# A change to a kernel

A Trainium2 kernel in raw Bass. Each change is traced through the code before it is run; then its result is given, and at the end why.

## The inputs

From the reference program:

~~~python
kernel_name = 'mk_xattn_ffn_d1_seqx_r8_5e642c'
~~~

The reference program's inputs, by name, type and shape:

~~~text
x: float32 [1, 1024, 128]
ctx_1024: float32 [1, 6404, 128]
mask_BxS2_bk0: bool [1, 6404]
L0_xattn_qn_w: float32 [128]
L0_xattn_qn_b: float32 [128]
L0_xattn_cn_w: float32 [128]
L0_xattn_cn_b: float32 [128]
L0_xattn_Wq: float32 [128, 128]
L0_xattn_bq: float32 [128]
L0_xattn_Wk: float32 [128, 128]
L0_xattn_bk: float32 [128]
L0_xattn_Wv: float32 [128, 128]
L0_xattn_bv: float32 [128]
L0_xattn_Wo: float32 [128, 128]
L0_xattn_bo: float32 [128]
L0_ffn_norm_scale: float32 [128]
L0_ffn_w_router: float32 [8, 128]
L0_ffn_w_up: float32 [8, 512, 128]
L0_ffn_w_down: float32 [8, 128, 256]
~~~

## The kernel

This version passes the check below. Parts that the changes do not touch are left out, as marked.

~~~python
from contextlib import ExitStack
import numpy as np
import concourse.bass as bass
from concourse import mybir
from concourse.alu_op_type import AluOpType as ALU
F32 = mybir.dt.float32
BF16 = mybir.dt.bfloat16
I32 = mybir.dt.int32
U8 = mybir.dt.uint8
U32 = mybir.dt.uint32
ACT = mybir.ActivationFunctionType
AX_X = mybir.AxisListType.X
P = 128
QUERIES, KEYS, DIM, HEADS = 1024, 6404, 128, 16
HEAD = DIM // HEADS
SCALE = HEAD ** -0.5
EXPERTS, HIDDEN = 8, 256
EPS_LN, EPS_RMS = 1e-5, 1e-6
BANK = 512
QT = QUERIES // P
QC = QUERIES // BANK
CHUNKS = -(-KEYS // BANK)
KT = CHUNKS * 4
ATT_T = -(-KEYS // P)
ATT_K = ATT_T * P
STEP_T = 3
STEPS = ATT_T // STEP_T
PAIRS = HEADS // 2
UNITS = 4
# ... lines 30 to 32 left out
PARTS = 3
VW = HEAD + 1
ROW_MASK, ROW_SHIFT = 96, 97
# ... lines 36 to 40 left out
C_IDENT, C_BLOCK, C_IOTA = 0, P, P + HEADS
C_W = C_IOTA + EXPERTS
W_Q, W_K, W_V, W_O, W_R = 0, DIM, 2 * DIM, 3 * DIM, 4 * DIM
W_W = W_R + EXPERTS
COLS = ["qn_w", "qn_b", "cn_w", "cn_b", "bq", "bk", "bv", "ns"]
def build(nc, x, ctx, mask, consts, weights, cols, bo, w_up, w_down, out, gap_limit=GAP_LIMIT):
    kparts_dram = nc.dram_tensor("kparts_dram", [PARTS, DIM, KT * P], BF16).ap()
    qparts_dram = nc.dram_tensor("qparts_dram", [PARTS, DIM, QUERIES], BF16).ap()
    attn_dram = nc.dram_tensor("attn_dram", [HEADS + 2, VW, QUERIES], F32).ap()
    with ExitStack() as es:
        def sb(name, shape, dt=F32):
            return es.enter_context(nc.sbuf_tensor(name, shape, dt))
        def sem(name):
            return es.enter_context(nc.semaphore(name))
        banks = es.enter_context(nc.psum_tensor("banks", [P, 8, BANK], F32))
        con = sb("con", [P, C_W])
        wts = sb("wts", [P, W_W])
        col = sb("col", [P, len(COLS)])
        bo_b = sb("bo_b", [P, DIM])
        x_in = sb("x_in", [P, QT, DIM])
        ctx_in = sb("ctx_in", [P, KT, DIM])
        wdown = sb("wdown", [P, EXPERTS + 1, 2, DIM])
        v_all = sb("v_all", [P, KT, HEADS, VW])
        kaug = sb("kaug", [P, 2, 2, ATT_K], BF16)
        qaug = sb("qaug", [P, HEADS, QUERIES], BF16)
        probs = sb("probs", [P, STEP_T * UNITS * BANK])
        v_step = sb("v_step", [P, STEP_T, 2, VW])
        z = sb("z", [P, 2, 4, P])
# ... lines 69 to 76 stand in the diff
        st6 = sb("st6", [P, KT, 6])
        mean = sb("mean", [P, KT])
# ... lines 79 to 84 stand in the diff
        mask_row = sb("mask_row", [KT, P], BF16)
        flag = sb("flag", [1, 2], I32)
        free = ctx_in[:].rearrange("p t d -> p (t d)")
        shift, shift_rest = free[0:HEADS, 0:QUERIES], free[0:HEADS, QUERIES:2 * QUERIES]
# ... lines 89 to 98 stand in the diff
        def late_view(k):
            return late[:, k * QUERIES:(k + 1) * QUERIES]
        den_b, attn_raw, attnT, x1, zf, acc, xs, xnT, hT_all, sg_all = (late_view(k) for k in range(10))
        tiles = lambda v: v.rearrange("p (t d) -> p t d", d=DIM)
        hT = [late_view(8).rearrange("p (j n) -> p j n", j=2), late_view(10).rearrange("p (j n) -> p j n", j=2)]
        sg = sg_all.rearrange("p (b n) -> p b n", b=2)
        sc8 = sb("sc8", [P, QT, 8])
        top8 = sb("top8", [P, QT, 8])
        idx8 = sb("idx8", [P, QT, 8], U32)
        idxf = sb("idxf", [P, QT, 2])
        wt2 = sb("wt2", [P, QT, 4])
        pick = sb("pick", [P, 2, QT, EXPERTS])
        gate = sb("gate", [P, QT, EXPERTS + 1])
        def W(at, n=DIM):
            return wts[:, at:at + n]
        def C(name):
            i = COLS.index(name)
            return col[:, i:i + 1]
        ident = con[:, C_IDENT:C_IDENT + P]
        block = con[:, C_BLOCK:C_BLOCK + HEADS]
        iota8 = con[:, C_IOTA:C_IOTA + EXPERTS]
        eps_ln, eps_rms = small[:, 0:1], small[:, 1:2]
# ... lines 121 to 126 left out
        vchain = sem("vchain")
        pchain = sem("pchain")
# ... lines 129 to 132 left out
        qn_ready = sem("qn_ready")
        q_projected = sem("q_projected")
        q_ready = sem("q_ready")
        qpart_ready = sem("qpart_ready")
# ... lines 137 to 142 stand in the diff
        projected = sem("projected")
# ... lines 144 to 150 stand in the diff
        mask_summed = sem("mask_summed")
        mask_ready = sem("mask_ready")
# ... lines 153 to 158 stand in the diff
        max_keys_loaded = sem("max_keys_loaded")
        max_scores_ready = sem("max_scores_ready")
        max_taken = sem("max_taken")
# ... lines 162 to 167 stand in the diff
        keys_loaded = [sem(f"keys_loaded{s}") for s in range(2)]
        pair_started = sem("pair_started")
        scores_ready = sem("scores_ready")
        probs_ready = sem("probs_ready")
# ... lines 172 to 179 stand in the diff
        squares_ready = sem("squares_ready")
        xs_ready = sem("xs_ready")
        xs_turned = sem("xs_turned")
        xn_ready = sem("xn_ready")
# ... lines 184 to 189 left out
        silu_ready = sem("silu_ready")
        h_ready = sem("h_ready")
        down_ready = sem("down_ready")
        acc_done = sem("acc_done")
# ... lines 194 to 205 stand in the diff
        def passed(i):
            return i + 1
        def through(i):
            return i + 1 + LEAD
        blk = es.enter_context(nc.Block())
        @blk.sync
        def _(sp):
            for b in range(2):
                sp.sem_inc(kparts_stored[b], 16)
            sp.dma_start(x_in[:], dram_tiles(x)).then_inc(x_loaded, 16)
            for dst, src in ((con[:], consts), (wts[:], weights), (col[:], cols),
                             (bo_b[:], bo.partition_broadcast(P))):
                sp.dma_start(dst, src).then_inc(small_loaded, 16)
            sp.dma_start(mask_u8[:], mask).then_inc(mask_loaded, 16)
            ct = dram_tiles(ctx)
            for g in range(STAT_GROUPS):
                sp.dma_start(ctx_in[:, g * STAT_T:(g + 1) * STAT_T, :],
                             ct[:, g * STAT_T:(g + 1) * STAT_T, :]).then_inc(ctx_loaded[g], 16)
            sp.wait_ge(qpart_ready, 3)
            sp.dma_start(qparts_dram.rearrange("a f n -> f a n"), qpart).then_inc(qparts_stored, 16)
            sp.wait_ge(qparts_stored, 16)
            sp.wait_ge(qaug_zeroed, 2)
            for a in range(PARTS):
                for b in range(PARTS):
# ... lines 230 to 253 stand in the diff
            sp.wait_ge(flag_ready, 1)
            bounded = sp.value_load(flag[0:1, 0:1], min_val=0, max_val=1)
            with sp.If(bounded == 0):
                with sp.Fori(0, PAIRS) as pair:
                    sp.wait_ge(max_pair_done, pair + 1)
# ... lines 259 to 273 stand in the diff
            store_sums(0, 0)
            with sp.Fori(0, PAIRS // 2 - 1) as j:
                store_sums(2 * j + 1, 1)
                reload_keys(2 * j + 2, 0)
                store_sums(2 * j + 2, 0)
                reload_keys(2 * j + 3, 1)
# ... lines 280 to 289 stand in the diff
                    sp.dma_start(wup[:, s, :], w_up[2 * j + s]).then_inc(wup_loaded[s], 16)
            for half in range(2):
                sp.wait_ge(acc_done, half + 1)
                n = slice(half * 4, half * 4 + 4)
                sp.dma_start(dram_tiles(out)[:, n, :], tiles(acc)[:, n, :]).then_inc(out_stored, 16)
# ... lines 295 to 321 stand in the diff
            act.sem_inc(evacuated, LEAD)
            act.wait_ge(consts_set, 2)
            for n in range(2):
                act.wait_ge(var_ready, n + 1)
                nc.scalar.activation(sd[:, 0:QT], tmp[:, 0, 0:QT], ACT.Sqrt, bias=eps_ln, scale=1.0 / DIM)\
                  .then_inc(sd_ready, 1)
            act.wait_ge(small_loaded, 64)
            for c in range(QC):
                act.wait_ge(zq_turned, c + 1)
                nc.scalar.activation(nT[:, c, :], banks[:, c, :], ACT.Identity, bias=C("qn_b"), scale=C("qn_w"))\
                  .then_inc(qn_ready, 1)
            for c in range(QC):
                act.wait_ge(q_projected, c + 1)
                nc.scalar.activation(qT[:, c * BANK:(c + 1) * BANK], banks[:, 2 + c, :], ACT.Identity, bias=C("bq"))\
                  .then_inc(q_ready, 1)
            for g in range(STAT_GROUPS):
                act.wait_ge(var_ready, 3 + g)
                s = slice(g * STAT_T, (g + 1) * STAT_T)
                nc.scalar.activation(sd[:, s], tmp[:, 0, s], ACT.Sqrt, bias=eps_ln, scale=1.0 / DIM)\
                  .then_inc(sd_ready, 1)
            def affine(i, b):
                act.wait_ge(turned, through(i))
                act.wait_ge(projected, passed(i))
                nc.scalar.activation(nT[:, b, :], banks[:, b, :], ACT.Identity, bias=C("cn_b"), scale=C("cn_w"))\
# ... lines 346 to 352 stand in the diff
                  .then_inc(part1_ready, 1)
                nc.scalar.activation(v_all[:, bass.ds(4 * i, 4), :, 0:HEAD],
                                     banks[:, 4 + b, :].rearrange("p (t h d) -> p t h d", t=4, d=HEAD),
                                     ACT.Copy).then_inc(evacuated, 1)
            affine(0, 0)
            with act.Fori(0, BODY_CHUNKS // 2) as j:
# ... lines 359 to 361 left out
            evacuate(BODY_CHUNKS, BODY_CHUNKS // 2, 0)
            act.preload_act_table(ACT.Exp)
            with act.Fori(0, PAIRS * STEPS) as it:
                for g in range(GROUPS):
                    s = GROUP * (g % 2)
                    act.wait_ge(scores_ready, GROUPS * it + g + 1)
                    nc.scalar.activation(probs[:, g * GW:(g + 1) * GW].rearrange("p (b n) -> p b n", n=BANK),
                                         banks[:, s:s + GROUP, :], ACT.Exp, scale=SCALE).then_inc(probs_ready, 1)
            act.wait_ge(var_ready, 3 + STAT_GROUPS)
            nc.scalar.activation(sd[:, 0:QT], tmp[:, 0, 0:QT], ACT.Sqrt, bias=eps_ln, scale=1.0 / DIM)\
              .then_inc(sd_ready, 1)
            act.wait_ge(squares_ready, 1)
            nc.scalar.activation(sd[:, QT:2 * QT], tmp[:, 2, 0:QT], ACT.Sqrt, bias=eps_rms, scale=1.0 / DIM)\
              .then_inc(sd_ready, 1)
            for c in range(QC):
                act.wait_ge(xs_turned, c + 1)
                nc.scalar.activation(xnT[:, c * BANK:(c + 1) * BANK], banks[:, 2 + c, :], ACT.Copy, scale=C("ns"))\
# ... lines 379 to 382 left out
            with act.Fori(0, 2 * EXPERTS) as r:
                for u in range(2):
                    act.wait_ge(up_gate_ready, 2 * r + u + 1)
# ... lines 386 to 401 stand in the diff
                nc.vector.tensor_tensor(tmp[:, 0, s], ve, vo, ALU.add)
                nc.vector.tensor_tensor(tmp[:, 1, s], me, mo, ALU.add)
                chain(nc.vector.tensor_tensor(tmp[:, 2, s], me, mo, ALU.subtract))
                nc.vector.tensor_scalar(mean[:, s], tmp[:, 1, s], 0.5, None, ALU.mult)
                chain(nc.vector.scalar_tensor_tensor(tmp[:, 3, s], tmp[:, 2, s], DIM / 4.0, tmp[:, 2, s],
                                                     ALU.mult, ALU.mult))
                nc.vector.tensor_tensor(tmp[:, 0, s], tmp[:, 0, s], tmp[:, 3, s], ALU.add).then_inc(var_ready, 1)
            def x_stats(src):
                for t in range(QT):
                    ins = nc.vector.bn_stats(st6[:, t, :], src[:, t, :])
                chain(ins)
                moments(0, QT)
            def normed(src, dst, done=None, each=None):
                for t in range(QT):
                    ins = nc.vector.tensor_scalar(dst[:, t, :], src[:, t, :], mean[:, t:t + 1], rstd[:, t:t + 1],
                                                  ALU.subtract, ALU.mult)
                    if each is not None and t % 4 == 3:
                        ins.then_inc(each, 1)
                return ins
# ... lines 421 to 428 left out
            chain(nc.vector.reciprocal(rstd[:, 0:QT], sd[:, 0:QT]))
            normed(zq, tiles(q_pos), each=zq_ready)
            dve.wait_ge(mask_loaded, 16)
            chain(nc.vector.tensor_copy(mask_f, mask_u8[:]))
            chain(nc.vector.tensor_reduce(small[0:KT, 2:3], mask_f, AX_X, ALU.add))
            nc.vector.memset(kmax[:], -3e38)
            nc.vector.memset(kmin[:], 3e38)
            nc.vector.memset(small[:, 3:4], 1.0).then_inc(mask_counted, 1)
            dve.wait_ge(mask_summed, 1)
            chain(nc.vector.tensor_scalar(small[0:1, 4:5], banks[0:1, 7, 0:1], KT * P - 0.5, None, ALU.is_lt))
            chain(nc.vector.tensor_tensor(mask_f[0:1, 0:1], mask_f[0:1, 0:1], small[0:1, 4:5], ALU.mult))
            nc.vector.tensor_scalar(mask_row[:], mask_f, MASKED, None, ALU.mult).then_inc(mask_ready, 1)
            for g in range(STAT_GROUPS):
                dve.wait_ge(ctx_loaded[g], 16)
                for t in range(g * STAT_T, (g + 1) * STAT_T):
                    ins = nc.vector.bn_stats(st6[:, t, :], ctx_in[:, t, :])
                chain(ins)
                moments(g * STAT_T, STAT_T)
# ... lines 447 to 470 stand in the diff
            chain(nc.vector.tensor_copy(qpart[:, 0, :], qT))
            chain(nc.vector.tensor_tensor(q_rest, qT, qpart[:, 0, :], ALU.subtract))
            chain(nc.vector.tensor_copy(qpart[:, 1, :], q_rest))
# ... lines 474 to 500 stand in the diff
                dve.sem_inc(max_taken, 1)
                dve.sem_inc(max_found, 1)
                with dve.Fori(0, HEADS) as h:
                    with dve.Fori(0, QT) as t:
                        for lot in range(3):
                            k = 3 * (QT * h + t) + lot
                            dve.wait_ge(max_scores_ready, k + 1)
                            dve.wait_ge(max_found, QT * h + t + 1)
                            src = banks[:, 0:6, :] if lot < 2 else banks[:, 0, 0:ATT_K - 12 * BANK]
                            nc.vector.tensor_reduce(small[:, 10 + lot:11 + lot], src,
                                                    mybir.AxisListType.XY if lot < 2 else AX_X, ALU.max)\
                              .then_inc(max_taken, 1)
                        dve.wait_ge(max_taken, 3 * (QT * h + t) + 4)
# ... lines 514 to 556 stand in the diff
                                              banks[:, c, :].rearrange("p (t d) -> p t d", d=DIM),
                                              x_in[:, 4 * c:4 * c + 4, :], ALU.add)
# ... lines 559 to 569 stand in the diff
                ins = nc.vector.tensor_scalar(tiles(xs)[:, t, :], tiles(zf)[:, t, :], rstd[:, QT + t:QT + t + 1],
# ... lines 571 to 578 stand in the diff
                ins = nc.vector.max(top8[:, t, :], sc8[:, t, :])
            chain(ins)
            nc.vector.tensor_tensor(wt2[:, :, 0], top8[:, :, 1], top8[:, :, 0], ALU.subtract).then_inc(top_ready, 1)
            for t in range(QT):
# ... lines 583 to 586 left out
            chain(nc.vector.tensor_scalar(wt2[:, :, 2], wt2[:, :, 1], 1.0, None, ALU.add))
            chain(nc.vector.reciprocal(wt2[:, :, 2], wt2[:, :, 2]))
            nc.vector.tensor_tensor(wt2[:, :, 3], wt2[:, :, 1], wt2[:, :, 2], ALU.mult)
            every = [P, QT, EXPERTS]
            for k in range(2):
                chain(nc.vector.tensor_tensor(pick[:, k, :, :], iota8.unsqueeze(1).to_broadcast(every),
# ... lines 593 to 599 stand in the diff
                dve.wait_ge(silu_ready, 2 * r + u + 1)
                nc.vector.tensor_tensor(hT[half][:, u, :], banks[:, 2 * u, :], sg[:, u, :], ALU.mult)\
                  .then_inc(h_ready, 1)
            def add_expert(r, half, expert):
                dve.wait_ge(down_ready, r + 1)
                for t in range(4):
                    k = 4 * half + t
                    ins = nc.vector.scalar_tensor_tensor(
                        tiles(acc)[:, k, :], banks[:, 4 + half, t * DIM:(t + 1) * DIM], gate[:, k, bass.ds(expert, 1)],
                        tiles(acc)[:, k, :], ALU.mult, ALU.add)
# ... lines 610 to 615 left out
            nc.vector.memset(small[0:1, 9:10], 0.0).then_inc(acc_done, 1)
            add_expert(2 * EXPERTS, 1, EXPERTS).then_inc(acc_done, 1)
        @blk.tensor
        def _(pe):
            pe.sem_inc(turned, LEAD)
            pe.sem_inc(projected, LEAD)
            pe.wait_ge(small_loaded, 64)
            def turn(dst, src, done):
                for t in range(4):
                    ins = nc.tensor.transpose(dst[:, t * P:(t + 1) * P], src[:, t, :], ident)
                ins.then_inc(done, 1)
# ... lines 627 to 632 left out
            for c in range(QC):
                pe.wait_ge(qn_ready, c + 1)
                nc.tensor.matmul(banks[:, 2 + c, :], W(W_Q), nT[:, c, :], start=True, stop=True)\
                  .then_inc(q_projected, 1)
            def turn_chunk(i, b):
                pe.wait_ge(z_ready, i + 1)
                pe.wait_ge(n_ready, i + 1)
                turn(banks[:, b, :], z[:, b, :, :], turned)
            def project(i, b):
                pe.wait_ge(n_ready, through(i))
                pe.wait_ge(evacuated, passed(i))
                nc.tensor.matmul(banks[:, 2 + b, :], W(W_K), nT[:, b, :], start=True, stop=True)
                for t in range(4):
                    ins = nc.tensor.matmul(banks[:, 4 + b, t * P:(t + 1) * P], nT[:, b, t * P:(t + 1) * P], W(W_V),
                                           start=True, stop=True)
                ins.then_inc(projected, 1)
            pe.wait_ge(q_ready, QC)
            turn_chunk(0, 0)
            with pe.Fori(0, BODY_CHUNKS // 2) as j:
                for b in range(2):
                    turn_chunk(2 * j + b + 1, 1 - b)
                    project(2 * j + b, b)
# ... lines 655 to 667 stand in the diff
            pe.wait_ge(qaug_loaded, 16 * PARTS * PARTS)
            pe.wait_ge(flag_ready, 1)
            queries = qaug[:].rearrange("p h n -> p (h n)")
            bounded = pe.value_load(flag[0:1, 0:1], min_val=0, max_val=1)
            with pe.If(bounded == 0):
                pe.sem_inc(max_pair_done, 1)
                with pe.Fori(0, PAIRS) as pair:
                    for hh in range(2):
                        with pe.Fori(0, QT) as t:
                            pe.wait_ge(max_keys_loaded, 16 * KAUG_DMAS * (pair + 1))
                            at = (2 * pair + hh) * QUERIES + t * P
                            for lot in range(3):
                                pe.wait_ge(max_taken, 3 * (QT * (2 * pair + hh) + t) + lot + 1)
                                for k in range(lot * 6 * BANK, min((lot + 1) * 6 * BANK, ATT_K), BANK):
                                    w = min(BANK, ATT_K - k)
                                    ins = nc.tensor.matmul(banks[:, k // BANK % 6, 0:w], queries[:, bass.ds(at, P)],
                                                           kaug[:, 1, hh, k:k + w], start=True, stop=True)
                                ins.then_inc(max_scores_ready, 1)
                    pe.wait_ge(max_taken, 3 * QT * (2 * pair + 2) + 1)
                    pe.sem_inc(max_pair_done, 1)
                pe.wait_ge(max_found, HEADS * QT + 1)
                for t in range(QT):
# ... lines 690 to 696 stand in the diff
                for k in range(GROUP):
                    tile, unit = divmod(GROUP * g + k, UNITS)
                    hh, c = divmod(unit, QC)
                    ins = nc.tensor.matmul(banks[:, GROUP * (g % 2) + k, :],
                                           kaug[:, s, hh, bass.ds((STEP_T * step + tile) * P, P)],
                                           queries[:, bass.ds((2 * pair + hh) * QUERIES + c * BANK, BANK)],
                                           start=True, stop=True)
                ins.then_inc(scores_ready, 1)
            def sums(tile):
                for unit in range(UNITS):
                    at = (tile * UNITS + unit) * BANK
                    ins = nc.tensor.matmul(banks[32 * unit:32 * unit + VW, 6, :], v_step[:, tile, unit // QC, :],
                                           probs[:, at:at + BANK], start=False, stop=False, skip_group_check=True)
                return ins
            def step_of(pair, step, s, started=None):
                scores(pair, step, s, 0)
                sums(1)
                scores(pair, step, s, 1)
                sums(2).then_inc(step_summed, 1)
                scores(pair, step, s, 2)
                scores(pair, step, s, 3)
                pe.wait_ge(v_staged, STEPS * pair + step + 2)
                ins = sums(0)
                if started is not None:
                    ins.then_inc(started, 1)
# ... lines 722 to 736 stand in the diff
                    ins.then_inc(out_projected, 1)
            for c in range(QC):
                pe.wait_ge(xs_ready, c + 1)
                turn(banks[:, 2 + c, :], tiles(xs)[:, 4 * c:4 * c + 4, :], xs_turned)
            pe.wait_ge(xn_ready, QC)
            for t in range(QT):
                ins = nc.tensor.matmul(banks[:, 4, t * EXPERTS:(t + 1) * EXPERTS], xnT[:, t * P:(t + 1) * P],
                                       W(W_R, EXPERTS), start=True, stop=True)
            ins.then_inc(routed, 1)
            def up(j, s, half, u):
                pe.wait_ge(h_ready, 2 * (4 * j + 2 * s + half) + u + 1)
                rhs = xnT[:, half * BANK:(half + 1) * BANK]
# ... lines 749 to 752 left out
            def down(half, slot):
                for t in range(4):
                    for u in range(2):
                        ins = nc.tensor.matmul(banks[:, 4 + half, t * P:(t + 1) * P], hT[half][:, u, t * P:(t + 1) * P],
# ... lines 757 to 766 left out
            pe.wait_ge(h_ready, 4 * EXPERTS + 2)
# ... lines 768 to 800 left out
~~~

## The check

Each version is built for the chip and then run in the instruction-level simulator with its race detector on. The run must end, and the outputs must be finite and agree with the reference within bounds. A version can fail by a data race, a semaphore race, a deadlock, NaN or inf, wrong values, a read of memory that it has not written, or a refusal by the build. The simulator fills memory that was never written with NaN and refuses most reads of bytes that still belong to an earlier tile.

## Change 1, to the kernel above

~~~diff
--- before.py
+++ after.py
@@ -69,8 +69,8 @@
         nT = sb("nT", [P, 2, BANK])
         wup = nT
         kf = sb("kf", [P, 2, BANK])
-        rest = sb("rest", [P, 2, BANK])
-        mask_f = rest[0:KT, 0, 0:P]
+        rest = sb("rest", [P, BANK])
+        mask_f = rest[0:KT, 0:P]
         kpart = sb("kpart", [P, 2, PARTS, BANK], BF16)
         kmax = sb("kmax", [P, BANK], BF16)
         kmin = sb("kmin", [P, BANK], BF16)
@@ -79,6 +79,7 @@
         tmp = sb("tmp", [P, 4, KT])
         sd = sb("sd", [P, KT])
         rstd = sb("rstd", [P, KT])
+        neg = sb("neg", [P, KT])
         small = sb("small", [P, 16])
         bnd = sb("bnd", [P, 4, HEADS])
         mask_u8 = sb("mask_u8", [KT, P], U8)
@@ -89,10 +90,12 @@
         shift_part = free[0:HEADS, 2 * QUERIES:4 * QUERIES].bitcast(BF16)[:, 0:PARTS * QUERIES].rearrange(
             "h (a n) -> h a n", a=PARTS)
         o_sb = free[:, 4 * QUERIES:5 * QUERIES].rearrange("p (s n) -> p s n", s=2)
-        qmax = free[:, 5 * QUERIES:5 * QUERIES + QT * HEADS].rearrange("p (t h) -> p t h", h=HEADS)
+        r_sb = free[:, 5 * QUERIES:6 * QUERIES].rearrange("p (s n) -> p s n", s=2)
+        qmax = free[:, 6 * QUERIES:6 * QUERIES + QT * HEADS].rearrange("p (t h) -> p t h", h=HEADS)
         def probs_view(k, n=QUERIES):
             return probs[:, k * QUERIES:k * QUERIES + n]
-        qT, q_rest, q_pos, q_neg = (probs_view(k) for k in range(4))
+        q_pos, q_neg, qT, q_rest = (probs_view(k) for k in range(4))
+        LATE = 2 * QUERIES
         qpart = probs[:, 4 * QUERIES:6 * QUERIES].bitcast(BF16)[:, 0:PARTS * QUERIES].rearrange(
             "p (a n) -> p a n", a=PARTS)
         late = kaug[:].rearrange("p a b n -> p (a b n)").bitcast(F32)
@@ -137,6 +140,7 @@
         qparts_stored = sem("qparts_stored")
         qaug_zeroed = sem("qaug_zeroed")
         qaug_loaded = sem("qaug_loaded")
+        z_scaled = sem("z_scaled")
         z_ready = sem("z_ready")
         turned = sem("turned")
         n_ready = sem("n_ready")
@@ -144,7 +148,8 @@
         part1_ready = sem("part1_ready")
         evacuated = sem("evacuated")
         parts_made = sem("parts_made")
-        rest_made = sem("rest_made")
+        neg_ready = sem("neg_ready")
+        probs_cleared = sem("probs_cleared")
         kparts_stored = [sem(f"kparts_stored{b}") for b in range(2)]
         kaug_set = sem("kaug_set")
         mask_counted = sem("mask_counted")
@@ -153,6 +158,7 @@
         fixed_rows = sem("fixed_rows")
         bnd_ready = sem("bnd_ready")
         bound_summed = sem("bound_summed")
+        gap_summed = sem("gap_summed")
         gap_ready = sem("gap_ready")
         gap_turned = sem("gap_turned")
         flag_ready = sem("flag_ready")
@@ -162,6 +168,7 @@
         max_pair_done = sem("max_pair_done")
         max_found = sem("max_found")
         max_turned = sem("max_turned")
+        max_split = sem("max_split")
         max_ready = sem("max_ready")
         shift_ready = sem("shift_ready")
         shift_loaded = sem("shift_loaded")
@@ -172,8 +179,11 @@
         v_staged = sem("v_staged")
         step_summed = sem("step_summed")
         o_copied = sem("o_copied")
+        o_floored = sem("o_floored")
+        bias_projected = sem("bias_projected")
         o_stored = [sem(f"o_stored{s}") for s in range(2)]
-        attn_loaded = sem("attn_loaded")
+        sums_ready = sem("sums_ready")
+        attn_loaded = [sem(f"attn_loaded{c}") for c in range(QC)]
         attn_ready = sem("attn_ready")
         out_projected = sem("out_projected")
         zf_ready = sem("zf_ready")
@@ -194,12 +204,13 @@
         out_stored = sem("out_stored")
         dram_tiles = lambda a: a.rearrange("(t p) d -> p t d", p=P)
         KAUG_DMAS = 2 * PARTS
-        def load_keys(eng, pair, slot, done):
+        STORE = 2 * UNITS * 16
+        def load_keys(eng, pair, slot, done, first=0, n=ATT_K):
             for hh in range(2):
                 for a in range(PARTS):
                     r = a * PARTS * HEAD
-                    dst = kaug[r:r + PARTS * HEAD, slot, hh, :]
-                    src = kparts_dram[:, bass.ds(pair * 2 * HEAD + hh * HEAD, HEAD), 0:ATT_K]
+                    dst = kaug[r:r + PARTS * HEAD, slot, hh, bass.ds(first, n)]
+                    src = kparts_dram[:, bass.ds(pair * 2 * HEAD + hh * HEAD, HEAD), bass.ds(first, n)]
                     eng.dma_start(dst, src).then_inc(done, 16)
         BODY_CHUNKS = CHUNKS - 1
         LEAD = 2
@@ -230,24 +241,23 @@
                     r = (a * PARTS + b) * HEAD
                     sp.dma_start(qaug[r:r + HEAD, :, :],
                                  qparts_dram[a].rearrange("(h d) n -> d h n", d=HEAD)).then_inc(qaug_loaded, 16)
-            sp.wait_ge(kaug_set, 2)
+            sp.wait_ge(kaug_set, 1)
             sp.wait_ge(mask_ready, 1)
             for s in range(2):
                 for hh in range(2):
                     sp.dma_start(kaug[ROW_MASK:ROW_MASK + 1, s, hh, :],
                                  mask_row[0:ATT_T, :]).then_inc(fixed_rows, 16)
-            def store_kparts(i, j, b):
-                sp.wait_ge(parts_made, 2 * through(i))
-                sp.dma_start(kparts_dram[:, :, bass.ds(i * BANK, BANK)].rearrange("a f n -> f a n"),
+            def store_kparts(i, j, b, last=False):
+                first = i * BANK
+                sp.wait_ge(parts_made, PARTS * through(i))
+                sp.dma_start(kparts_dram[:, :, bass.ds(first, BANK)].rearrange("a f n -> f a n"),
                              kpart[:, b, :, :]).then_inc(kparts_stored[b], 16)
+                sp.wait_ge(kparts_stored[b], 16 * (j + 2))
+                load_keys(sp, 0, 0, keys_loaded[0], first, ATT_K - BODY_CHUNKS * BANK if last else BANK)
             with sp.Fori(0, BODY_CHUNKS // 2) as j:
                 for b in range(2):
                     store_kparts(2 * j + b, j, b)
-            store_kparts(BODY_CHUNKS, BODY_CHUNKS // 2, 0)
-            sp.wait_ge(kparts_stored[0], 16 * (CHUNKS - CHUNKS // 2) + 16)
-            sp.wait_ge(kparts_stored[1], 16 * (CHUNKS // 2) + 16)
-            sp.wait_ge(fixed_rows, 64)
-            load_keys(sp, 0, 0, keys_loaded[0])
+            store_kparts(BODY_CHUNKS, BODY_CHUNKS // 2, 0, last=True)
             for s in range(2):
                 sp.dma_start(wup[:, s, :], w_up[s]).then_inc(wup_loaded[s], 16)
             sp.dma_start(wdown[:, 1:, :, :], w_down).then_inc(experts_loaded, 16)
@@ -259,15 +269,16 @@
                     load_keys(sp, pair, 1, max_keys_loaded)
                 sp.wait_ge(max_pair_done, PAIRS + 1)
             load_keys(sp, 1, 1, keys_loaded[1])
-            sp.wait_ge(shift_ready, 3)
+            sp.wait_ge(shift_ready, 1)
             for a in range(PARTS):
                 sp.dma_start(qaug[ROW_SHIFT + a:ROW_SHIFT + a + 1, :, :], shift_part[:, a, :])\
                   .then_inc(shift_loaded, 16)
             def store_sums(pair, s):
-                sp.wait_ge(o_copied, pair + 1)
+                sp.wait_ge(sums_ready, pair + 1)
                 for g in range(UNITS):
-                    sp.dma_start(attn_dram[bass.ds(2 * pair + g // QC, 1), :, g % QC * BANK:(g % QC + 1) * BANK],
-                                 o_sb[32 * g:32 * g + VW, s, :]).then_inc(o_stored[s], 16)
+                    head, n, at = bass.ds(2 * pair + g // QC, 1), slice(g % QC * BANK, (g % QC + 1) * BANK), 32 * g
+                    sp.dma_start(attn_dram[head, 0:HEAD, n], o_sb[at:at + HEAD, s, :]).then_inc(o_stored[s], 16)
+                    sp.dma_start(attn_dram[head, HEAD:VW, n], r_sb[at + HEAD:at + VW, s, :]).then_inc(o_stored[s], 16)
             def reload_keys(pair, s):
                 sp.wait_ge(pair_started, pair)
                 load_keys(sp, pair, s, keys_loaded[s])
@@ -280,10 +291,12 @@
             store_sums(PAIRS - 1, 1)
             store_sums(PAIRS, 0)
             for s in range(2):
-                sp.wait_ge(o_stored[s], 64 * (PAIRS // 2 + 2 - s))
-            sp.dma_start(den_b, attn_dram[2:, HEAD:HEAD + 1, :].to_broadcast([HEADS, HEAD, QUERIES]))\
-              .then_inc(attn_loaded, 16)
-            sp.dma_start(attn_raw, attn_dram[2:, 0:HEAD, :]).then_inc(attn_loaded, 16)
+                sp.wait_ge(o_stored[s], STORE * (PAIRS // 2 + 2 - s))
+            for c in range(QC):
+                n = slice(c * BANK, (c + 1) * BANK)
+                sp.dma_start(attn_raw[:, n], attn_dram[2:, 0:HEAD, n]).then_inc(attn_loaded[c], 16)
+                sp.dma_start(den_b[:, n], attn_dram[2:, HEAD:VW, n].to_broadcast([HEADS, HEAD, BANK]))\
+                  .then_inc(attn_loaded[c], 16)
             with sp.Fori(1, EXPERTS // 2) as j:
                 for s in range(2):
                     sp.wait_ge(up_ready, 2 * QC * (2 * j + s - 1))
@@ -295,27 +308,34 @@
             sp.wait_ge(out_stored, 32)
         @blk.gpsimd
         def _(pool):
-            n = [0]
+            links = [0]
             def chain(ins):
-                n[0] += 1
+                links[0] += 1
                 ins.then_inc(pchain, 1)
-                pool.wait_ge(pchain, n[0])
-            chain(pool.memset(qaug[:].bitcast(F32), 0.0))
-            pool.memset(qaug[ROW_MASK:ROW_MASK + 1, :, :], 1.0).then_inc(qaug_zeroed, 2)
-            kz = kaug[64:96, :, :, :].bitcast(F32)
-            pool.memset(kz, 0.0).then_inc(kaug_set, 1)
-            pool.memset(kaug[96:P, :, :, :], 1.0).then_inc(kaug_set, 1)
-            pool.wait_ge(kaug_set, 2)
+                pool.wait_ge(pchain, links[0])
+            two_ones = float(np.array([0x3F803F80], np.uint32).view(np.float32)[0])
+            chain(pool.memset(qaug[64:P, :, :].bitcast(F32), 0.0))
+            pool.memset(qaug[ROW_MASK:ROW_MASK + 1, :, :].bitcast(F32), two_ones).then_inc(qaug_zeroed, 2)
             pool.wait_ge(qaug_zeroed, 2)
-            pool.sem_inc(rest_made, LEAD)
-            def take_rest(i, b):
-                pool.wait_ge(part1_ready, i + 1)
-                pool.wait_ge(parts_made, 2 * passed(i))
-                pool.tensor_tensor(rest[:, b, :], kf[:, b, :], kpart[:, b, 0, :], ALU.subtract).then_inc(rest_made, 1)
+            pool.memset(kaug[64:P, :, :, :].bitcast(F32), two_ones).then_inc(kaug_set, 1)
+            pool.wait_ge(kaug_set, 1)
+            pool.wait_ge(neg_ready, 1)
+            def norm_chunk(i, b):
+                pool.wait_ge(turned, passed(i))
+                each = [P, 4, DIM]
+                pool.tensor_tensor(z[:, b, :, :], ctx_in[:, bass.ds(4 * i, 4), :],
+                                   rstd[:, bass.ds(4 * i, 4)].unsqueeze(2).to_broadcast(each), ALU.mult)\
+                    .then_inc(z_scaled, 1)
+                pool.wait_ge(z_scaled, i + 1)
+                ins = pool.tensor_tensor(z[:, b, :, :], z[:, b, :, :],
+                                         neg[:, bass.ds(4 * i, 4)].unsqueeze(2).to_broadcast(each), ALU.add)
+                ins.then_inc(z_ready, 1)
             with pool.Fori(0, BODY_CHUNKS // 2) as j:
                 for b in range(2):
-                    take_rest(2 * j + b, b)
-            take_rest(BODY_CHUNKS, 0)
+                    norm_chunk(2 * j + b, b)
+            norm_chunk(BODY_CHUNKS, 0)
+            pool.wait_ge(qparts_stored, 16)
+            pool.memset(probs[:, LATE:], 0.0).then_inc(probs_cleared, 1)
         @blk.scalar
         def _(act):
             act.sem_inc(n_ready, LEAD)
@@ -346,7 +366,7 @@
                   .then_inc(n_ready, 1)
             def evacuate(i, j, b):
                 act.wait_ge(projected, through(i))
-                act.wait_ge(rest_made, passed(i))
+                act.wait_ge(parts_made, PARTS * passed(i))
                 nc.scalar.activation(kf[:, b, :], banks[:, 2 + b, :], ACT.Identity, bias=C("bk"))
                 act.wait_ge(kparts_stored[b], 16 * j + 16)
                 nc.scalar.activation(kpart[:, b, 0, :], banks[:, 2 + b, :], ACT.Identity, bias=C("bk"))\
@@ -386,16 +406,16 @@
                     nc.scalar.activation(sg[:, u, :], banks[:, 2 * u + 1, :], ACT.Silu).then_inc(silu_ready, 1)
         @blk.vector
         def _(dve):
-            n = [0]
+            links = [0]
             def chain(ins):
-                n[0] += 1
+                links[0] += 1
                 ins.then_inc(vchain, 1)
-                dve.wait_ge(vchain, n[0])
+                dve.wait_ge(vchain, links[0])
             dve.memset(eps_ln, EPS_LN).then_inc(consts_set, 1)
             dve.memset(eps_rms, EPS_RMS).then_inc(consts_set, 1)
-            dve.sem_inc(parts_made, 2 * LEAD)
-            dve.sem_inc(o_stored[0], 64)
-            dve.sem_inc(o_stored[1], 64)
+            dve.sem_inc(parts_made, PARTS * LEAD)
+            dve.sem_inc(o_stored[0], STORE)
+            dve.sem_inc(o_stored[1], STORE)
             def moments(at, cnt):
                 s = slice(at, at + cnt)
                 me, ve, mo, vo = (st6[:, s, k] for k in (1, 2, 4, 5))
@@ -447,24 +467,18 @@
             for g in range(STAT_GROUPS):
                 dve.wait_ge(sd_ready, 3 + g)
             chain(nc.vector.reciprocal(rstd[:], sd[:]))
+            nc.vector.scalar_tensor_tensor(neg[:], mean[:], -1.0, rstd[:], ALU.mult, ALU.mult).then_inc(neg_ready, 1)
             nc.vector.memset(v_all[:, :, :, HEAD:VW], 1.0)
-            def norm_chunk(i, b):
-                dve.wait_ge(turned, passed(i))
-                for t in range(4):
-                    k = 4 * i + t
-                    ins = nc.vector.tensor_scalar(z[:, b, t, :], ctx_in[:, bass.ds(k, 1), :],
-                                                  mean[:, bass.ds(k, 1)], rstd[:, bass.ds(k, 1)],
-                                                  ALU.subtract, ALU.mult)
-                ins.then_inc(z_ready, 1)
             def split_chunk(i, j, b):
                 dve.wait_ge(part1_ready, i + 1)
-                dve.wait_ge(parts_made, 2 * through(i - 1))
+                dve.wait_ge(parts_made, PARTS * through(i - 1))
+                nc.vector.tensor_tensor(rest[:], kf[:, b, :], kpart[:, b, 0, :], ALU.subtract).then_inc(parts_made, 1)
                 nc.vector.tensor_tensor(kmax[:], kmax[:], kpart[:, b, 0, :], ALU.max)
                 nc.vector.tensor_tensor(kmin[:], kmin[:], kpart[:, b, 0, :], ALU.min)
-                dve.wait_ge(rest_made, through(i))
-                nc.vector.tensor_copy(kpart[:, b, 1, :], rest[:, b, :]).then_inc(parts_made, 1)
-                dve.wait_ge(parts_made, 2 * through(i) - 1)
-                nc.vector.tensor_tensor(kpart[:, b, 2, :], rest[:, b, :], kpart[:, b, 1, :], ALU.subtract)\
+                dve.wait_ge(parts_made, PARTS * through(i) - 2)
+                nc.vector.tensor_copy(kpart[:, b, 1, :], rest[:]).then_inc(parts_made, 1)
+                dve.wait_ge(parts_made, PARTS * through(i) - 1)
+                nc.vector.tensor_tensor(kpart[:, b, 2, :], rest[:], kpart[:, b, 1, :], ALU.subtract)\
                   .then_inc(parts_made, 1)
             for c in range(QC):
                 dve.wait_ge(q_ready, c + 1)
@@ -474,27 +488,44 @@
             nc.vector.tensor_tensor(qpart[:, 2, :], q_rest, qpart[:, 1, :], ALU.subtract).then_inc(qpart_ready, 3)
             nc.vector.tensor_scalar(q_pos, qT, 0.0, None, ALU.max)
             chain(nc.vector.tensor_scalar(q_neg, qT, 0.0, None, ALU.min))
-            norm_chunk(0, 0)
             with dve.Fori(0, BODY_CHUNKS // 2) as j:
                 for b in range(2):
-                    norm_chunk(2 * j + b + 1, 1 - b)
                     split_chunk(2 * j + b, j, b)
             split_chunk(BODY_CHUNKS, BODY_CHUNKS // 2, 0)
-            dve.wait_ge(parts_made, 2 * through(CHUNKS - 1))
+            def split_general(c):
+                n = slice(c * BANK, (c + 1) * BANK)
+                k = 3 * c
+                nc.vector.tensor_copy(shift_part[:, 0, n], shift[:, n]).then_inc(max_split, 1)
+                dve.wait_ge(max_split, k + 1)
+                nc.vector.tensor_tensor(shift_rest[:, n], shift[:, n], shift_part[:, 0, n], ALU.subtract)\
+                  .then_inc(max_split, 1)
+                dve.wait_ge(max_split, k + 2)
+                nc.vector.tensor_copy(shift_part[:, 1, n], shift_rest[:, n]).then_inc(max_split, 1)
+                dve.wait_ge(max_split, k + 3)
+                nc.vector.tensor_tensor(shift_part[:, 2, n], shift_rest[:, n], shift_part[:, 1, n], ALU.subtract)
+            def split_shift(src, c):
+                n = slice(c * BANK, (c + 1) * BANK)
+                chain(nc.vector.tensor_copy(shift_part[:, 0, n], src))
+                chain(nc.vector.tensor_tensor(shift_rest[:, n], src, shift_part[:, 0, n], ALU.subtract))
+                chain(nc.vector.tensor_copy(shift_part[:, 1, n], shift_rest[:, n]))
+                chain(nc.vector.tensor_tensor(shift_part[:, 2, n], shift_rest[:, n], shift_part[:, 1, n], ALU.subtract))
+            dve.wait_ge(parts_made, PARTS * through(CHUNKS - 1))
             nc.vector.tensor_reduce(small[:, 5:6], kmax[:], AX_X, ALU.max)
             chain(nc.vector.tensor_reduce(small[:, 6:7], kmin[:], AX_X, ALU.min))
-            nc.vector.tensor_scalar(bnd[:, 0, :], block, small[:, 5:6], None, ALU.mult)
-            chain(nc.vector.tensor_scalar(bnd[:, 1, :], block, small[:, 6:7], None, ALU.mult))
-            chain(nc.vector.tensor_tensor(bnd[:, 2, :], bnd[:, 0, :], bnd[:, 1, :], ALU.subtract))
-            nc.vector.tensor_scalar(bnd[:, 3, :], bnd[:, 2, :], -1.0, None, ALU.mult).then_inc(bnd_ready, 1)
-            dve.wait_ge(bound_summed, 1)
-            nc.vector.tensor_copy(shift.rearrange("h (c n) -> h c n", c=QC), banks[0:HEADS, 6:8, :])
-            chain(nc.vector.tensor_reduce(small[0:HEADS, 7:8], banks[0:HEADS, 0:2, :], mybir.AxisListType.XY, ALU.max))
-            nc.vector.memset(small[0:1, 9:10], 0.0).then_inc(gap_ready, 1)
+            nc.vector.tensor_scalar(bnd[:, 0, :], block, small[:, 5:6], -1.0, ALU.mult, ALU.mult)
+            chain(nc.vector.tensor_scalar(bnd[:, 1, :], block, small[:, 6:7], -1.0, ALU.mult, ALU.mult))
+            nc.vector.tensor_tensor(bnd[:, 2, :], bnd[:, 1, :], bnd[:, 0, :], ALU.subtract)
+            nc.vector.tensor_tensor(bnd[:, 3, :], bnd[:, 0, :], bnd[:, 1, :], ALU.subtract).then_inc(bnd_ready, 1)
+            for c in range(QC):
+                dve.wait_ge(bound_summed, c + 1)
+                split_shift(banks[0:HEADS, 6 + c, :], c)
+            dve.wait_ge(gap_summed, 1)
+            nc.vector.tensor_reduce(small[0:HEADS, 7:8], banks[0:HEADS, 0:2, :], mybir.AxisListType.XY, ALU.max)\
+              .then_inc(gap_ready, 1)
             dve.wait_ge(gap_turned, 1)
             chain(nc.vector.tensor_reduce(small[0:1, 9:10], banks[0:1, 2, 0:HEADS], AX_X, ALU.max))
-            chain(nc.vector.tensor_scalar(flag[0:1, 0:1], small[0:1, 9:10], gap_limit / SCALE, None, ALU.is_le))
-            nc.vector.memset(flag[0:1, 1:2], 0).then_inc(flag_ready, 1)
+            nc.vector.tensor_scalar(flag[0:1, 0:1], small[0:1, 9:10], gap_limit / SCALE, None, ALU.is_le)\
+              .then_inc(flag_ready, 1)
             dve.wait_ge(flag_ready, 1)
             bounded = dve.value_load(flag[0:1, 0:1], min_val=0, max_val=1)
             with dve.If(bounded == 0):
@@ -514,43 +545,51 @@
                         nc.vector.tensor_reduce(qmax[:, bass.ds(t, 1), bass.ds(h, 1)], small[:, 10:13], AX_X, ALU.max)\
                           .then_inc(max_found, 1)
                 dve.wait_ge(max_turned, 1)
-                nc.vector.tensor_copy(shift.rearrange("h (c n) -> h c n", c=QC), banks[0:HEADS, 6:8, :])\
-                  .then_inc(max_ready, 1)
-                dve.wait_ge(max_ready, 1)
-            chain(nc.vector.tensor_scalar(shift, shift, -1.0, None, ALU.mult))
-            chain(nc.vector.tensor_copy(shift_part[:, 0, :], shift))
-            chain(nc.vector.tensor_tensor(shift_rest, shift, shift_part[:, 0, :], ALU.subtract))
-            chain(nc.vector.tensor_copy(shift_part[:, 1, :], shift_rest))
-            nc.vector.tensor_tensor(shift_part[:, 2, :], shift_rest, shift_part[:, 1, :], ALU.subtract)\
-              .then_inc(shift_ready, 3)
-            dve.wait_ge(qparts_stored, 16)
-            chain(nc.vector.memset(banks[:, 6, :], 0.0))
-            chain(nc.vector.memset(v_step[:], 0.0))
-            nc.vector.memset(probs[:], 0.0).then_inc(v_staged, 1)
+                for c in range(QC):
+                    n = slice(c * BANK, (c + 1) * BANK)
+                    nc.vector.tensor_scalar(shift[:, n], banks[0:HEADS, 6 + c, :], -1.0, None, ALU.mult)\
+                      .then_inc(max_ready, 1)
+                    dve.wait_ge(max_ready, c + 1)
+                    split_general(c)
+            nc.vector.memset(small[0:1, 8:9], 0.0).then_inc(shift_ready, 1)
+            nc.vector.memset(banks[:, 6, :], 0.0)
+            nc.vector.memset(v_step[:], 0.0).then_inc(v_staged, 1)
             def stage(pair, step):
                 nc.vector.tensor_copy(v_step[:], v_all[:, bass.ds(STEP_T * step, STEP_T), bass.ds(2 * pair, 2), :])\
                   .then_inc(v_staged, 1)
             def take_sums(pair, j, s):
-                dve.wait_ge(o_stored[s], 64 * j + 64)
+                dve.wait_ge(o_stored[s], STORE * (j + 1))
                 nc.vector.tensor_copy(o_sb[:, s, :], banks[:, 6, :]).then_inc(o_copied, 1)
-            nc.vector.tensor_tensor(x_in[:], x_in[:], bo_b[:].unsqueeze(1).to_broadcast([P, QT, DIM]), ALU.add)
+                dve.wait_ge(o_copied, pair + 1)
+            def invert_sums(pair, s):
+                nc.vector.tensor_scalar(r_sb[:, s, :], o_sb[:, s, :], 1e-30, None, ALU.max).then_inc(o_floored, 1)
+                dve.wait_ge(o_floored, pair + 1)
+                nc.vector.reciprocal(r_sb[:, s, :], r_sb[:, s, :]).then_inc(sums_ready, 1)
+            chain(nc.vector.tensor_tensor(x_in[:], x_in[:], bo_b[:].unsqueeze(1).to_broadcast([P, QT, DIM]), ALU.add))
+            dve.wait_ge(bias_projected, 1)
+            chain(nc.vector.tensor_copy(bo_b[:], banks[:, 7, 0:DIM]))
+            chain(nc.vector.tensor_tensor(x_in[:], x_in[:], bo_b[:].unsqueeze(1).to_broadcast([P, QT, DIM]), ALU.add))
+            nc.vector.memset(wdown[:, 0, :, :], 0.0)
+            nc.vector.memset(gate[:, :, 0:1], 0.0)
             with dve.Fori(0, PAIRS // 2) as j:
                 for s in range(2):
                     pair = 2 * j + s
                     dve.wait_ge(step_summed, STEPS * pair + 1)
                     take_sums(pair, j, s)
-                    dve.wait_ge(o_copied, pair + 1)
                     nc.vector.memset(banks[:, 6, :], 0.0)
                     stage(pair, 0)
+                    invert_sums(pair, s)
                     with dve.Fori(1, STEPS) as step:
                         dve.wait_ge(step_summed, STEPS * pair + step + 1)
                         stage(pair, step)
             dve.wait_ge(step_summed, STEPS * PAIRS + 1)
             take_sums(PAIRS, PAIRS // 2, 0)
-            dve.wait_ge(attn_loaded, 32)
-            chain(nc.vector.reciprocal(den_b, den_b))
-            chain(nc.vector.tensor_tensor(attn_raw, attn_raw, den_b, ALU.mult))
-            nc.vector.tensor_scalar(attnT, attn_raw, C("bv"), None, ALU.add).then_inc(attn_ready, 1)
+            invert_sums(PAIRS, 0)
+            for c in range(QC):
+                n = slice(c * BANK, (c + 1) * BANK)
+                dve.wait_ge(attn_loaded[c], 32)
+                nc.vector.tensor_tensor(attnT[:, n], attn_raw[:, n], den_b[:, n], ALU.mult).then_inc(attn_ready, 1)
+            nc.vector.memset(hT[1], 0.0).then_inc(h_ready, 2)
             for c in range(QC):
                 dve.wait_ge(out_projected, c + 1)
                 ins = nc.vector.tensor_tensor(tiles(x1)[:, 4 * c:4 * c + 4, :],
@@ -559,11 +598,11 @@
             chain(ins)
             x_stats(tiles(x1))
             dve.wait_ge(sd_ready, 3 + STAT_GROUPS)
-            chain(nc.vector.reciprocal(rstd[:, 0:QT], sd[:, 0:QT]))
-            chain(normed(tiles(x1), tiles(zf)))
-            nc.vector.tensor_tensor(acc, x1, zf, ALU.add)
-            chain(nc.vector.tensor_tensor(xs, zf, zf, ALU.mult))
-            nc.vector.tensor_reduce(tmp[:, 2, 0:QT], tiles(xs), AX_X, ALU.add).then_inc(squares_ready, 1)
+            x8 = slice(0, QT)
+            chain(nc.vector.reciprocal(rstd[:, x8], sd[:, x8]))
+            chain(nc.vector.tensor_tensor(tmp[:, 1, x8], tmp[:, 0, x8], rstd[:, x8], ALU.mult))
+            nc.vector.tensor_tensor(tmp[:, 2, x8], tmp[:, 1, x8], rstd[:, x8], ALU.mult).then_inc(squares_ready, 1)
+            normed(tiles(x1), tiles(zf))
             dve.wait_ge(sd_ready, 4 + STAT_GROUPS)
             chain(nc.vector.reciprocal(rstd[:, QT:2 * QT], sd[:, QT:2 * QT]))
             for t in range(QT):
@@ -571,8 +610,7 @@
                                               None, ALU.mult)
                 if t % 4 == 3:
                     ins.then_inc(xs_ready, 1)
-            nc.vector.memset(wdown[:, 0, :, :], 0.0)
-            nc.vector.memset(hT[1], 0.0).then_inc(h_ready, 2)
+            nc.vector.tensor_tensor(acc, x1, zf, ALU.add)
             dve.wait_ge(routed, 1)
             chain(nc.vector.tensor_copy(sc8[:], banks[:, 4, 0:QT * 8].rearrange("p (t e) -> p t e", e=8)))
             for t in range(QT):
@@ -593,7 +631,6 @@
                                               idxf[:, :, k:k + 1].to_broadcast(every), ALU.is_equal))
                 chain(nc.vector.tensor_tensor(pick[:, k, :, :], pick[:, k, :, :],
                                               wt2[:, :, 2 + k:3 + k].to_broadcast(every), ALU.mult))
-            nc.vector.memset(gate[:, :, 0:1], 0.0)
             chain(nc.vector.tensor_tensor(gate[:, :, 1:], pick[:, 0, :, :], pick[:, 1, :, :], ALU.add))
             def hidden(r, u, half):
                 dve.wait_ge(up_ready, 2 * r + u + 1)
@@ -655,13 +692,15 @@
             project(BODY_CHUNKS, 0)
             pe.wait_ge(bnd_ready, 1)
             pe.wait_ge(evacuated, through(CHUNKS - 1))
-            for bank, hi, lo in ((6, 0, 1), (0, 2, 3)):
+            for bank, hi, lo, done in ((6, 0, 1, bound_summed), (0, 2, 3, None)):
                 for c in range(QC):
                     n = slice(c * BANK, (c + 1) * BANK)
                     nc.tensor.matmul(banks[0:HEADS, bank + c, :], bnd[:, hi, :], q_pos[:, n], start=True, stop=False)
                     ins = nc.tensor.matmul(banks[0:HEADS, bank + c, :], bnd[:, lo, :], q_neg[:, n],
                                            start=False, stop=True)
-            ins.then_inc(bound_summed, 1)
+                    if done is not None:
+                        ins.then_inc(done, 1)
+            ins.then_inc(gap_summed, 1)
             pe.wait_ge(gap_ready, 1)
             nc.tensor.matmul(banks[0:1, 2, 0:HEADS], small[0:HEADS, 7:8], ident[0:HEADS, 0:HEADS],
                              start=True, stop=True).then_inc(gap_turned, 1)
@@ -690,7 +729,11 @@
                     ins = nc.tensor.matmul(banks[0:HEADS, 6 + t // 4, t % 4 * P:(t % 4 + 1) * P], qmax[:, t, :], ident,
                                            start=True, stop=True)
                 ins.then_inc(max_turned, 1)
+            pe.wait_ge(shift_ready, 1)
+            nc.tensor.matmul(banks[:, 7, 0:DIM], C("bv").to_broadcast([P, P]), W(W_O), start=True, stop=True)\
+              .then_inc(bias_projected, 1)
             pe.wait_ge(shift_loaded, 16 * PARTS)
+            pe.wait_ge(probs_cleared, 1)
             pe.wait_ge(v_staged, 1)
             def scores(pair, step, s, g):
                 pe.wait_ge(probs_ready, GROUPS * (STEPS * pair + step) + g + 1)
@@ -722,15 +765,16 @@
             pe.sem_inc(probs_ready, 2)
             with pe.Fori(0, PAIRS // 2) as j:
                 for s in range(2):
-                    pe.wait_ge(keys_loaded[s], 16 * KAUG_DMAS * (j + 1))
+                    pe.wait_ge(keys_loaded[s], 16 * KAUG_DMAS * (j + (1 if s else CHUNKS)))
                     step_of(2 * j + s, 0, s, pair_started)
                     with pe.Fori(1, STEPS) as step:
                         step_of(2 * j + s, step, s)
             pe.wait_ge(probs_ready, GROUPS * STEPS * PAIRS + 2)
             sums(1)
             sums(2).then_inc(step_summed, 1)
-            pe.wait_ge(attn_ready, 1)
             for t in range(QT):
+                if t % 4 == 0:
+                    pe.wait_ge(attn_ready, t // 4 + 1)
                 ins = nc.tensor.matmul(banks[:, t // 4, t % 4 * P:(t % 4 + 1) * P], attnT[:, t * P:(t + 1) * P], W(W_O),
                                        start=True, stop=True)
                 if t % 4 == 3:
~~~

### Trace

1. Hunks in order.
 - `rest` loses its slot dimension; `mask_f` follows. `neg` [P,52] is added.
 - `r_sb` takes `free` 5120..6143 and `qmax` moves to 6144. `q_pos, q_neg, qT, q_rest` take `probs` views 0..3; `LATE` = 2048.
 - Semaphores: `z_scaled`, `neg_ready`, `probs_cleared`, `gap_summed`, `max_split`, `o_floored`, `bias_projected`, `sums_ready`, `attn_loaded` as a list; `rest_made` goes.
 - `load_keys` gains a column range; `STORE` = 128.
 - sync: `kaug_set` wait is 1; key loads for pair 0 come chunk by chunk; the wait on `fixed_rows` goes; `store_sums` issues 8 DMAs; attention reload is per half.
 - gpsimd: memsets rewritten, normalises context chunks, clears `probs[:, LATE:]`.
 - scalar: `evacuate` waits on `parts_made`.
 - vector: three-part split, negated bounds, split per half, reciprocal before the store, bias folding, moved memsets, analytic squares.
 - tensor: per-bank `bound_summed`, a bias matmul in bank 7, new waits.

2. Sizes: `ctx_in` is 52*128 = 6656 floats; `qmax` ends at 6144+128 = 6272. SBUF shrinks by 2048 and grows by 208 bytes per partition. Views fit.

3. `parts_made` starts at 3*2 = 6. Chunk 0 waits 3*through(-1) = 6, writes `rest` (7), waits 7, copies part 1 (8), waits 8, part 2 (9 = 3*through(0)). Chunk 12 ends at 45 = 3*15. `evacuate(i)` waits 3*(i+1), that is chunk i-2 split, before it rewrites `kf[:, b]`. Single-slot `rest` is rewritten only after the previous chunk's last part. Closed.

4. gpsimd memsets. `qaug[64:P]` is zeroed, row 96 set to paired bf16 ones; rows 0..71 come by DMA after `qaug_zeroed`, so rows 72..95 and 100..127 are zero against ones in `kaug`. Keys fill `kaug` rows 0..71. `sp.wait_ge(kaug_set, 1)` orders the memset before every DMA into rows 64 up. Closed.

5. `norm_chunk` on gpsimd: chunk i waits `turned` i+1 (start 2), so chunk i-2 has been read from `z[:, b]`. The add waits `z_scaled` i+1, which covers the core-to-core caution too. `neg` and `rstd` are written by vector before `neg_ready`. Does vector overwrite `ctx_in` through `shift_part` while gpsimd reads? Vector waits `bound_summed`, which the tensor engine raises after `turn_chunk(12, 0)` waited `z_ready` 13. Closed.

6. `pool.memset(probs[:, LATE:], 0.0)` waits only `qparts_stored`, yet vector reads `qT` for `q_pos` and `q_neg` after `qpart_ready`. Is that ordered? `norm_chunk(12)` first waits `turned` 13, chunk 10 turned. Before that turn the tensor engine passed `project(8)`, needing `evacuated` 9, chunks 0..6; chunk 6's `evacuate` needed chunks 0..4 split, and the splits follow the chained `q_neg`. Ordered. The first `sums(1)` and `sums(2)` read 2048..6143, cleared and waited on by `probs_cleared`; `sums(0)` reads 0..2047 after exponent groups 0 and 1.

7. Bounds: `bnd` 0 and 1 are the negated products, so bank 6/7 hold the negated shift; rows 2 and 3 are max-min and min-max as before. `split_shift(banks[0:HEADS, 6 + c, :], c)` starts after bank 6+c is summed while the tensor engine writes other banks. The general path rewrites `shift_part` with its own `max_split` counts 1..6, then `shift_ready`. Closed.

8. Bias matmul: `C("bv").to_broadcast([P, P])` is a stationary operand with element step 0 and partitions in dim 0; it yields bv times W_O on every row. It writes bank 7 after `shift_ready`, so after vector's reads there. Vector reads it after `bias_projected`, with chained updates of `x_in`. Weights sum to one, so folding is exact.

9. Sums: `o_stored[s]` starts 128. Pair 0 waits 128, pair 2 waits 256, the last take 640 = 128+4*128. Final waits are 768 = 128+5*128 and 640 = 128+4*128. The floor 1e-30 keeps reciprocals finite at 1e30. Reload halves raise `attn_loaded[c]` to 32, and `attn_ready` c+1 gates the projection. Closed.

10. Key counts on slot 0: 13 chunks of 6 DMAs give 16*6*13, matching `CHUNKS` at j = 0; each reload adds 96. The last range is 6528-6144 = 384. Each store is waited at 16*(j+2): 32 first, 128 last. Closed.

11. Mask row. The DMA `kaug[ROW_MASK:ROW_MASK + 1, s, hh, :]` from `mask_row` raises `fixed_rows`, four times, to 64. Formerly `sp.wait_ge(fixed_rows, 64)` stood before `load_keys(sp, 0, 0, keys_loaded[0])`, so `keys_loaded` carried the order to the tensor engine. That line is removed. Who waits on `fixed_rows` now? The sync program is fully visible after the diff: none. The tensor engine waits `qaug_loaded`, `flag_ready`, `shift_loaded`, `probs_cleared`, `v_staged`, `keys_loaded[s]`: none. The omitted tensor lines ahead of query projection precede the mask DMAs' own `mask_ready` dependency chain (the mask sum must come from the tensor engine), and the first omitted scalar lines fill the chunk loop; neither had reason to hold this wait.

12. Could another semaphore stand in? The later key DMAs are issued on the same queue, but write rows 0..71 under other semaphores. The Trainium skill's page "DMA: Bandwidth & Descriptors" says completion is not FIFO per issuing engine and only the full count shows that a DMA's data landed. `shift_loaded` is raised by the DMAs into `qaug` rows 97..99. `scores` reads `kaug[:, s, hh, ...]` over all partitions, row 96 included, in both slots; the general path reads slot 1 too. So a DMA write and a matmul read of row 96 have no wait on `fixed_rows` between them.

13. Remaining places: `squares_ready` uses tmp0*rstd*rstd, the sum of squares of `zf`, with chains between; `acc` follows x1 and `zf`; `hT[1]` is cleared after `attn_loaded`, when `kaug` is no longer read. `wdown[:, 0]` is disjoint from the expert load. No further fault.

14. Weighing: timing gives the mask rows many microseconds, so values would likely be right, and no count stalls. The wait on `fixed_rows` of step 11 is missing on every schedule, and the race detector should name the pair. Forecast: a data race on `kaug` row 96 between the mask DMA and the score matmuls.

Verdict before the run: it fails with a data race (chance of passing: 13 in 100).

### Result

The version failed with a semaphore race.

~~~text
SemaphoreRace: The program ends on core 0 but no engine of the core is ordered after these semaphore increments. Wait for each on core 0 before the program ends (a plain Pool drain also waits for Pool's own DMAs):
  semaphore $138 fixed_rows: SP (I-79) (incremented it to 16), SP (I-80) (incremented it to 32), SP (I-81) (incremented it to 48), SP (I-82) (incremented it to 64)
~~~

## Trying a fix

Steps 11 and 12 found this fault. `fixed_rows`, semaphore $138, is the one they describe; SP (I-79) to (I-82) are the four mask-row DMAs, taking it from 16 to 64. A tensor-engine wait for 64 before the `bounded` branch also covers both score paths.

~~~diff
--- before.py
+++ after.py
@@ -706,4 +706,5 @@
                              start=True, stop=True).then_inc(gap_turned, 1)
             pe.wait_ge(qaug_loaded, 16 * PARTS * PARTS)
+            pe.wait_ge(fixed_rows, 64)
             pe.wait_ge(flag_ready, 1)
             queries = qaug[:].rearrange("p h n -> p (h n)")
~~~

The four DMAs add 16 each, so the wait for 64 is reached once and orders every later read of `kaug` row 96, as well as the reuse of `kaug` by the late views, after them. Those DMAs depend only on `kaug_set` and `mask_ready`, both raised earlier, so no cycle arises. The remaining risk is a data race or wrong value that this report hid; the other counts appear closed. Chance of passing: 85 in 100.

The patched version passed the check.

The patched version passed, which confirms the missing wait; it was not run on a chip. The patch cures the fault and keeps the chunk-by-chunk key loads. The general branch and bias matmul now queue behind the mask DMAs too. `sp.wait_ge(fixed_rows, 64)` before the sync program's `flag_ready` wait would also serve. "depend only on `kaug_set` and `mask_ready`" is false: sync waits for `qpart_ready`, `qparts_stored` and `qaug_zeroed` first. That no cycle arises is borne out by the pass; the increment of `mask_summed`, which `mask_ready` needs, stands in left-out lines.

## Why change 1 failed

The deciding rule is the message's: an engine must be ordered after each DMA's semaphore increment before the program ends. In the passing kernel the sync program's wait preceded the key loads, so `keys_loaded` carried the order on to the tensor engine.

On a chip, the Trainium skill's DMA page says only the full count shows landed data. Whether the missing wait does harm there was not run.

The trace in hindsight. Steps 11 and 12 reached the cause. Step 14 misnamed its report: it assumed that the checker would report the accesses to `kaug` row 96 as unordered, and never asked what it says of a semaphore raised to 64 and waited on by nobody. The check lists "a semaphore race" separately, and step 11 had already found the orphaned increments, so a semaphore race deserved weighing against a data race. That the checker reports the program-end rule here, and not the pair of accesses, is shown only by the message.

Step 11 also argued from omitted lines ("neither had reason to hold this wait"); the message, not that argument, settles that no engine waits. Step 8 gives a wrong ground for the fold ("Weights sum to one, so folding is exact"): the earlier kernel already added `C("bv")` after the division, so the fold needs only that the projection is linear, and its rounding may differ.

To carry over. When a change removes a wait on a DMA's semaphore, list every remaining wait on that semaphore: if none is left, this checker reports as a semaphore race those of its increments that no engine of the core is ordered after when the program ends (a plain Pool drain also waits for Pool's own DMAs), and the reader of those bytes may have lost its order as well.
